# A change to a kernel

A Trainium2 kernel in Tile. Each change is traced through the code before it is run; then its result is given, and at the end why.

## The inputs

From the reference program:

~~~python
kernel_name = 'mk_conv_attn_hybrid_d4_conv_nhwc96_1f976d'
~~~

The reference program's inputs, by name, type and shape:

~~~text
x: float32 [4, 64, 64, 96]
L0_conv_in_proj_w: float32 [384, 96]
L0_conv_conv_w: float32 [192, 1, 3, 3]
L0_conv_conv_b: float32 [192]
L0_conv_x_proj_weight: float32 [4, 38, 192]
L0_conv_dt_projs_weight: float32 [4, 192, 6]
L0_conv_dt_projs_bias: float32 [4, 192]
L0_conv_A_logs: float32 [768, 16]
L0_conv_Ds: float32 [768]
L0_conv_out_norm_w: float32 [192]
L0_conv_out_norm_b: float32 [192]
L0_conv_out_proj_w: float32 [96, 192]
L1_conv_in_proj_w: float32 [768, 192]
L1_conv_conv_w: float32 [384, 1, 3, 3]
L1_conv_conv_b: float32 [384]
L1_conv_x_proj_w: float32 [4, 44, 384]
L1_conv_dt_w: float32 [4, 384, 12]
L1_conv_dt_b: float32 [4, 384]
L1_conv_A_logs: float32 [1536, 16]
L1_conv_Ds: float32 [1536]
L1_conv_out_norm_w: float32 [384]
L1_conv_out_norm_b: float32 [384]
L1_conv_out_proj_w: float32 [192, 384]
L2_attn_Wqkv: float32 [96, 288]
L2_attn_bqkv: float32 [288]
L2_attn_Wff: float32 [96, 96]
L2_attn_bff: float32 [96]
L2_ffn_W1: float32 [384, 96]
L2_ffn_b1: float32 [384]
L2_ffn_W2: float32 [96, 384]
L2_ffn_b2: float32 [96]
L3_attn_Wqkv: float32 [96, 288]
L3_attn_bqkv: float32 [288]
L3_attn_Wff: float32 [96, 96]
L3_attn_bff: float32 [96]
L3_ffn_W1: float32 [384, 96]
L3_ffn_b1: float32 [384]
L3_ffn_W2: float32 [96, 384]
L3_ffn_b2: float32 [96]
~~~

## The kernel

This version passes the check below. Parts that the changes do not touch are left out, as marked.

~~~python
from contextlib import ExitStack
from itertools import count
import concourse.bass as bass
import concourse.tile as tile
from concourse import mybir
F32 = mybir.dt.float32
F16 = mybir.dt.float16
F8 = mybir.dt.float8e5
AF = mybir.ActivationFunctionType
ALU = mybir.AluOpType
AX = mybir.AxisListType
PSUM = bass.MemoryType.PSUM
DRAM = bass.MemoryType.DRAM
ET = mybir.EngineType
IN_ORDER = {ET.PE, ET.DVE, ET.Activation, ET.Pool}
NB, HH, WW, CH = 4, 64, 64, 96
LTOK = HH * WW
WF = WW // 2 + 1
NST = 16
# ... lines 20 to 26 stand in the diff
        self.pre = pre
        self.NI, self.PI, self.KI = NI, P // NI, KI
        self.DI = C * self.PI
        self.NR, self.L, self.nat = NR, NR * 64, nat
        self.R, self.M = R, R + 2 * NST
        self.parts = parts
        self.rows = [(sum(rows[:i]), n) for i, n in enumerate(rows)]
        self.segs = [(sum(segs[:i]), n) for i, n in enumerate(segs)]
        self.eps = eps
CFG0 = Cfg("l0", 2, 1, HH, 0, 6, [(0, 32), (32, 64)], [8] * 8, [512] * 8, 1e-5)
CFG1 = Cfg("l1", 1, 2, WF, 1, 12, [(0, WF)], [8, 8, 6, 6, 5], [512, 512, 384, 384, 320], 1e-5)
def spread(flat, n, inner):
    return flat.rearrange("p (r i) -> p i r", i=inner)
class Env:
    def __init__(self, tc, psum, wide=1):
        self.tc, self.nc, self.psum, self.wide = tc, tc.nc, psum, wide
        self.plain = tc.nc.vector if wide > 1 else tc.nc.gpsimd
        self.later, self.queue, self.done = [], [], {None}
        self.key = self.task = self.wants = None
    def defer(self, fn):
        self.later.append(fn)
    def pool(self, name):
        return self.tc.tile_pool(name=name, bufs=1, reuse_waits="tile")
    def add(self, key, task):
        self.queue.append((key, task))
    def flush(self):
        later, self.later = self.later, []
        for fn in later:
            fn()
    def step(self, kind):
        self.flush()
        if self.task is None:
            if not self.queue:
                return False
            self.key, self.task = self.queue.pop(0)
# ... lines 62 to 64 left out
        try:
            self.wants = next(self.task)
        except StopIteration:
            assert not self.later
            self.done.add(self.key)
            self.task = self.wants = None
# ... lines 71 to 74 left out
    def finish(self):
        while self.task is not None or self.queue:
            self.step(self.wants)
def together(tasks, width):
    tasks, active = list(tasks), []
    while tasks or active:
        while tasks and len(active) < width:
            active.append(tasks.pop(0))
        for task in list(active):
            try:
                yield next(task)
            except StopIteration:
                active.remove(task)
class Inputs:
    def __init__(self, blk, sp, xf, chunks, half, nm, w):
        self.blk, self.sp, self.xf, self.half, self.nm, self.w = blk, sp, xf, half, nm, w
        self.todo = [
            (c, r, n) for c in chunks for p0, p1 in blk.cfg.parts for r, n in blk.rows_of(p0, p1, half == 0)
        ]
        self.ahead, self.wi = [], {}
        for _ in range(2):
            self.load()
    def load(self):
        if not self.todo:
            return
        sp, cfg, nc = self.sp, self.blk.cfg, self.blk.nc
        c, r, n = self.todo.pop(0)
        if c not in self.wi:
            t = sp.tile([CH, cfg.KI, 2, cfg.PI], F32, name=f"{cfg.pre}_wi_{self.nm}_{c}", tag=f"wi{self.w}", bufs=2)
            nc.sync.dma_start(out=t, in_=self.blk.w["inw"][:, :, :, c, :])
# ... lines 105 to 109 left out
        self.ahead.append((self.wi[c], x))
    def take(self):
        self.load()
        return self.ahead.pop(0)
class Block:
    def __init__(self, tc, pool, cfg, w, ident, dram):
        self.tc, self.nc, self.cfg, self.dram, self.w = tc, tc.nc, cfg, dram, w
        self.ident = ident
        nc = tc.nc
        def load(name, shape, src=None):
            t = pool.tile(list(shape), F32, name=f"{cfg.pre}_{name}", tag=f"{cfg.pre}{name}")
            nc.sync.dma_start(out=t, in_=w[name] if src is None else src)
            return t
        self.xpw = load("xpw", (P, C, 4, cfg.NI * cfg.M))
        self.dtw = load("dtw", (cfg.NI * cfg.M, 4, C * P))
        self.dtb = load("dtb", (P, C, 4))
        self.conv_b = load("conv_b", (P, C))
        self.lnw = load("lnw", (P, C))
        self.lnb = load("lnb", (P, C))
        self.mean_w = load("mean_w", (P, P))
        self.A = load("alog", (P, C, 4, NST))
        nc.scalar.activation(self.A, self.A, AF.Exp)
        nc.vector.tensor_scalar(self.A, self.A, -1.0, None, ALU.mult)
        self.eps = pool.tile([P, 1], F32, name=cfg.pre + "_eps", tag=cfg.pre + "eps")
        nc.vector.memset(self.eps, cfg.eps)
        self.skip = pool.tile([P, C, P], F32, name=cfg.pre + "_skip", tag=cfg.pre + "skip")
        self.diag = dram.tile([P, C, 9, P], F32, name=cfg.pre + "_diagd", tag=cfg.pre + "diagd")
        with tc.tile_pool(name=cfg.pre + "ini", bufs=1) as ip:
            ds = ip.tile([P, C, 4], F32, name=cfg.pre + "_ds", tag="ds")
            nc.sync.dma_start(out=ds, in_=w["ds"])
            dsum = ip.tile([P, C], F32, name=cfg.pre + "_dsum", tag="dsum")
            nc.vector.tensor_reduce(dsum, ds, AX.X, ALU.add)
            convw = self.convw = pool.tile([P, C, 9], F32, name=cfg.pre + "_convw", tag=cfg.pre + "convw")
            nc.sync.dma_start(out=convw, in_=w["conv_w"])
            for c in range(C):
                nc.vector.tensor_scalar(self.skip[:, c, :], ident, dsum[:, c : c + 1], None, ALU.mult)
                diag = ip.tile([P, 9, P], F32, name=f"{cfg.pre}_diag{c}", tag="diag", bufs=2)
                for t in range(9):
                    nc.vector.tensor_scalar(diag[:, t, :], ident, convw[:, c, t : t + 1], None, ALU.mult)
                nc.sync.dma_start(out=self.diag[:, c], in_=diag)
    def dram_tile(self, name, shape, g, bufs=NB):
        pre = self.cfg.pre
        return self.dram.tile(list(shape), F32, name=f"{pre}_{name}_{g}", tag=f"{pre}{name}", bufs=bufs)
    def in_proj(self, out, wi, half, xin, n):
        cfg = self.cfg
# ... lines 155 to 165 left out
    def rows_of(self, p0, p1, halo):
        cfg = self.cfg
# ... lines 168 to 170 left out
        blocks = [(r, min(8, hi - r)) for r in range(lo, hi, 8)]
        if blocks[-1][1] < 4 and len(blocks) > 1:
# ... lines 173 to 175 left out
            blocks = [(lo + sum(sizes[:i]), s) for i, s in enumerate(sizes)]
# ... lines 177 to 184 left out
    def project(self, E, g, io):
        nc, cfg = self.nc, self.cfg
        NR, xf, W = cfg.NR, io["xf"], min(E.wide, C)
        io["u"] = u = [self.dram_tile(f"u{j}", (P, C, cfg.L), g) for j in range(2)]
        PR = max(b - a for a, b in cfg.parts)
        def chunk(sp, inputs, c, w):
# ... lines 191 to 194 left out
            for p0, p1 in cfg.parts:
# ... lines 196 to 208 left out
                yield from self.visits(E, inputs, self.rows_of(p0, p1, True), 0, nm, to_pad)
# ... lines 210 to 215 left out
                for t in range(9 if vector else 0):
# ... lines 217 to 220 left out
                    if t == 0:
                        yield
                        nc.vector.tensor_scalar(o, v, k, self.conv_b[:, c : c + 1], ALU.mult, ALU.add)
                    else:
                        nc.vector.scalar_tensor_tensor(o, v, k, o, ALU.mult, ALU.add)
                    yield
                for r, n in cfg.rows:
# ... lines 228 to 245 left out
                if W == 1:
# ... lines 247 to 249 left out
                if W == 1:
                    yield from self.flip_part(sp, g, c, p0, p1, uh, u[1 - cfg.nat])
        with E.pool(f"{cfg.pre}pj{g}") as sp:
            if W == 1:
# ... lines 254 to 256 left out
                for c in range(C):
                    yield from chunk(sp, inputs, c, 0)
                return
            yield from together([chunk(sp, Inputs(self, sp, xf, [c], 0, g, c), c, c) for c in range(C)], W)
            nc.scalar.preload_act_table_set(EXP_LN)
    def flip_part(self, sp, g, c, p0, p1, uh, out):
        nc, cfg = self.nc, self.cfg
        pr, PR = p1 - p0, max(b - a for a, b in cfg.parts)
        ut = sp.tile([P, 64, PR], F32, name=f"ut_{cfg.pre}_{g}_{c}_{p0}", tag="h0", bufs=2)
        for w in range(0, 64, 8):
            yield LATE
# ... lines 268 to 274 left out
    def flip(self, E, g, io):
        cfg = self.cfg
        PR = max(b - a for a, b in cfg.parts)
        todo = [(c, p0, p1) for c in range(C) for p0, p1 in cfg.parts]
        with E.pool(f"{cfg.pre}fl{g}") as sp:
            def load(c, p0, p1):
                uh = sp.tile([P, PR * 64], F32, name=f"fl_{cfg.pre}_{g}_{c}_{p0}", tag="fl", bufs=2)
                n = (p1 - p0) * 64
                self.nc.sync.dma_start(out=uh[:, :n], in_=io["u"][cfg.nat][:, c, p0 * 64 : p1 * 64])
                return uh
            nxt = load(*todo[0])
            for _ in range(8):
                yield
            for n, (c, p0, p1) in enumerate(todo):
                uh, nxt = nxt, load(*todo[n + 1]) if n + 1 < len(todo) else None
                yield from self.flip_part(sp, g, c, p0, p1, uh, io["u"][1 - cfg.nat])
        yield
    def gate(self, E, g, io):
        nc, cfg = self.nc, self.cfg
        io["gz"] = gz = self.dram_tile("gz", (P, C, cfg.L), g)
        PR = max(b - a for a, b in cfg.parts)
        with E.pool(f"{cfg.pre}gt{g}") as sp:
            inputs = Inputs(self, sp, io["xf"], range(C), 1, g, 0)
            for _ in range(8):
                yield
            for c in range(C):
                for p0, p1 in cfg.parts:
                    nm, pr = f"{cfg.pre}_{g}_{c}_{p0}", p1 - p0
                    zh = sp.tile([P, PR * 64], F32, name=f"zh_{nm}", tag="h0", bufs=2)
                    def to_z(r, n, pz):
                        nc.scalar.copy(zh[:, (r - p0) * 64 : (r - p0 + n) * 64], pz[:, : n * 64])
                    yield from self.visits(E, inputs, self.rows_of(p0, p1, False), 1, nm, to_z)
                    yield BURST
                    nc.scalar.activation(zh[:, : pr * 64], zh[:, : pr * 64], AF.Silu)
# ... lines 309 to 321 stand in the diff
                yt = sp.tile([P, 2, 2, C * P], F32, name=f"yt_{nm}", tag=f"yt{b % W}", bufs=2)
                nc.sync.dma_start(
                    out=yt[: n * 64, 0], in_=yn[:, r * 64 : (r + n) * 64, :].rearrange("k t c -> t k c")
                )
                for m in range(n):
                    nc.sync.dma_start(out=yt[m * 64 : (m + 1) * 64, 1], in_=yo[r + m])
                ut = sp.tile([P, C, P], F32, name=f"ut_{nm}", tag=f"ut{b % W}", bufs=2)
# ... lines 329 to 336 stand in the diff
                for b, (r, nr) in blocks:
                    n = nr * 64
                    nm = f"{cfg.pre}_{g}_{r}"
                    z = sp.tile([P, C, 512], F32, name=f"zb_{nm}", tag=f"zb{w}")
                    nc.sync.dma_start(out=z[:, :, :n], in_=gz[:, :, r * 64 : r * 64 + n])
                    y = sp.tile([P, C, 512], F32, name=f"yb_{nm}", tag=f"yb{w}")
                    for i in range(0, nr, 2):
                        m = min(2, nr - i) * 64
                        yt, ut = nxt
                        more = next(todo, None)
                        nxt = load(*more) if more else None
# ... lines 348 to 353 left out
                        for c in range(C):
                            for k in range(4):
                                nc.tensor.matmul(
                                    ps[:, c, :m],
                                    yt[:m, k // 2, k % 2, c * P : (c + 1) * P],
                                    self.ident[:m, :m],
# ... lines 360 to 390 left out
                    for c in range(C if W == 1 else 0):
# ... lines 392 to 394 left out
                        nc.vector.tensor_tensor(y[:, c, :n], pz[:, :n], z[:, c, :n], ALU.mult)
                    if W > 1:
                        yield LATE
                    for c in range(C if W > 1 else 0):
                        nc.vector.scalar_tensor_tensor(
                            y[:, c, :n], y[:, c, :n], self.lnb[:, c : c + 1], z[:, c, :n], ALU.add, ALU.mult
                        )
                    yield
# ... lines 403 to 410 stand in the diff
        self.k, self.a, self.S, self.first, self.last = k, a, S, first, last
        self.rev = k >= 2
        self.nm = f"{self.cfg.pre}_{ph.g}_{k}_{a}"
# ... lines 414 to 425 stand in the diff
    nc = tc.nc
    NBK = SM // P
    NQ = NST // 4
    sp = ctx.enter_context(tc.tile_pool(name="scan", bufs=1))
    ps = ctx.enter_context(tc.tile_pool(name="scanps", bufs=1, space=PSUM))
# ... lines 431 to 439 stand in the diff
        z.u = sp.tile([P, C, SM], F32, name=f"us_{z.nm}", tag="us")
        nc.sync.dma_start(out=z.u[:, :, : z.S], in_=z.ph.io["u"][z.k % 2][:, :, z.a : z.a + z.S])
    def prepare(z):
        blk, cfg, k, S, nm = z.blk, z.cfg, z.k, z.S, z.nm
        rows = cfg.NI * cfg.M
        def room():
            return ps.tile([P, 512], F32, name=f"pp_{nm}", tag="pp")
        z.xd = blk.dram_tile("xd", (rows, SM), nm, bufs=4)
        if z.u is None:
# ... lines 449 to 454 left out
        for c in range(C):
            nc.tensor.matmul(px[:rows, :S], blk.xpw[:, c, k, :], u[:, c, :S], start=(c == 0), stop=(c == C - 1))
# ... lines 457 to 459 left out
        nc.scalar.copy(xs[:rows, :S], px[:rows, :S])
        nc.sync.dma_start(out=z.xd[:, :S], in_=xs[:rows, :S])
        yield
        z.delta = sp.tile([P, C, SM], F32, name=f"delta_{nm}", tag="delta", bufs=2)
        for c in range(C):
            pd = room()
            nc.tensor.matmul(pd[:, :S], blk.dtw[:, k, c * P : (c + 1) * P], xs[:rows, :S], start=True, stop=True)
            yield
            yield
            nc.scalar.activation(z.delta[:, c, :S], pd[:, :S], AF.Identity, bias=blk.dtb[:, c, k : k + 1])
# ... lines 470 to 476 left out
        pbv = pb[:, : NBK * rows].rearrange("p (b m) -> p b m", b=NBK)
        for i, (t, n) in enumerate(z.blocks):
            nc.tensor.transpose(pbv[:n, i, :], xs[:rows, t : t + n], ident[:rows, :rows])
        z.bt = sp.tile([P, NBK, rows], F32, name=f"bt_{nm}", tag=f"bt{cfg.pre}", bufs=2)
# ... lines 481 to 489 left out
        if z.after and z.after.ph.needs[z.after.k % 2] in E.done:
            load_u(z.after)
        yield
        z.dut = sp.tile([P, NBK, C, P], F32, name=f"dut_{nm}", tag="dut", bufs=2)
        for c in range(C):
            pt = room().rearrange("p (b d) -> p b d", b=NBK)
            for i, (t, n) in enumerate(z.blocks):
                nc.tensor.transpose(pt[:n, i, :], z.du[:, c, t : t + n], ident)
# ... lines 498 to 500 left out
    def broadcast(z, n, many, what):
        cfg, S = z.cfg, z.S
        NI, PI = cfg.NI, cfg.PI
        t = sp.tile([P, many, SM], F32, name=f"bc{what}_{z.nm}_{n}", tag=f"bc{what}", bufs=2)
        for i in range(NI):
            r = i * cfg.M + cfg.R + what * NST + n
            nc.sync.dma_start(
                out=t[i * PI : (i + 1) * PI, :, :S],
                in_=z.xd[r : r + many, :S].rearrange("(o n) l -> o n l", o=1).to_broadcast([PI, many, S]),
# ... lines 510 to 515 left out
    def make_bx(z, q):
        NI, PI, M, R = z.cfg.NI, z.cfg.PI, z.cfg.M, z.cfg.R
        for j in range(2):
            t = sp.tile([P, NBK, C, P], F32, name=f"bx_{z.nm}_{q}_{j}", tag="bx", bufs=4)
            z.bx[q, j] = t
            for b, (_, n) in enumerate(z.blocks):
                for i in range(NI):
                    m = i * M + R + 4 * q + j
                    ch = slice(i * PI, (i + 1) * PI)
# ... lines 525 to 528 left out
    class Pieces:
        def __init__(self, z, q, halves):
            self.gen, self.halves = make_bx(z, q), halves
            self.left = 2 * z.cfg.NI * len(z.blocks)
        def take(self, skip=False):
# ... lines 534 to 536 left out
            for _ in range(n):
                next(self.gen, None)
    def drain(gen):
        for _ in gen:
            pass
    turn = count()
    def room(st, j):
        return ps.tile([P, 512], F32, name=f"ab_{st.nm}_{j}", tag=f"ab{next(turn) % 3}")
# ... lines 545 to 560 left out
    def front_b(st):
        S = st.z.S
# ... lines 563 to 595 left out
    def multiply(st):
        z = st.z
        m, n = 4 - len(st.kept), 4 * st.q
# ... lines 599 to 605 left out
    def accumulate(st, hc, first=False, last=False):
        z = st.z
        if first:
            z.acc[st.c] = ps.tile([P, 512], F32, name=f"acc_{z.nm}_{st.c}", tag=f"acc{st.c}").rearrange(
                "p (b d) -> p b d", b=NBK
            )
        blocks = list(enumerate(z.blocks))
        for b, (t, m) in blocks[:: -1 if last else 1]:
            nc.tensor.matmul(
                z.acc[st.c][:m, b, :],
                hc[:, t : t + m],
                ident,
                start=(first and b == 0),
# ... lines 619 to 621 left out
    def add_rest(st):
        m = 4 - len(st.kept)
        for j in range(m):
            accumulate(st, st.h[:, j], last=(st.q == NQ - 1 and j == m - 1))
    def add_kept(st, j):
        accumulate(st, st.hk[j], first=(st.q == 0 and j == 0))
    def open_segment(z, before):
        if z.first:
# ... lines 630 to 634 left out
    def close_chunk(st):
        z, c = st.z, st.c
        y = sp.tile([P, NBK, P], F32, name=f"y_{st.nm}", tag="y", bufs=2)
        for lo, hi, n in z.runs:
            nc.scalar.copy(y[:n, lo:hi], z.acc[c][:n, lo:hi])
            t = z.a + lo * P
            nc.sync.dma_start(
                out=z.ph.io["y"][z.k % 2][z.k // 2, t : t + (hi - lo) * n, c * P : (c + 1) * P].rearrange(
# ... lines 643 to 646 left out
    steps = [Step(z, q, c) for z in segs for q in range(NQ) for c in range(C)]
    none = iter(())
    with tc.manual_schedule(engines=IN_ORDER):
        drain(prepare(segs[0]))
        drain(make_bx(segs[0], 0))
        fetch_b(segs[0], 0)
        fetch_c(segs[0], 0)
# ... lines 654 to 658 left out
        before = older = None
        more, pgen, pwants, at, due = Pieces(segs[0], 1, 4), none, None, 0, 0.0
        def prepare_more(kind):
# ... lines 662 to 664 left out
            pwants = next(pgen, LATE)
            return True
        def slot(kind, hold=False):
# ... lines 668 to 672 left out
            due = min(due + st.z.ph.rate / 3, 3.0)
            for _ in range(min(int(due), 1 + (due >= 2.0))):
                due -= E.step(kind)
        def burst():
            if BURST in (pwants, E.wants):
                E.flush()
            if pwants is BURST:
                return prepare_more(BURST)
            if E.wants is BURST:
# ... lines 682 to 684 left out
        for i, st in enumerate(steps):
            z, q, c, S = st.z, st.q, st.c, st.z.S
            nxt = steps[i + 1] if i + 1 < len(steps) else None
            if q == 0 and c == 0:
                after = z.after
                fresh = at == 0 or z.ph is not segs[at - 1].ph
                if fresh:
                    z.ph.io["y"] = [z.blk.dram_tile(f"y{j}", (2, z.cfg.L, C * P), z.ph.g) for j in range(2)]
                open_segment(z, segs[at - 1] if at else None)
                if after:
                    E.require(after.ph.needs[after.k % 2])
                pgen, pwants = prepare(after) if after else none, None
                at += 1
# ... lines 698 to 703 stand in the diff
                elif after:
                    drain(pgen)
                    more = Pieces(after, 0, 4)
                    fetch_b(after, 0)
            if c == 1:
                if q + 1 < NQ:
                    fetch_c(z, q + 1)
                elif after:
                    fetch_c(after, 0)
            if older:
                add_rest(older)
            if before and 3 in before.kept:
# ... lines 716 to 749 left out
            if 3 in st.kept:
                multiply_kept(st, 3)
            more.take(skip=long and c == C - 1)
            slot(LATE)
            older, before = before, st
        multiply(before)
        if 3 in before.kept:
# ... lines 757 to 761 left out
def normalized(E, ins, grp, eps, g, images, out, dram):
    nc = E.nc
    xn = dram.tile([CH, len(images), LTOK], F32, name=f"xn_{g}", tag="xn", bufs=NB)
    out["xf"] = xn
    bufs = 3 if E.wide == 1 else 16
    with E.pool(f"gn{g}") as sp:
        kept = {}
        def load(b, q):
            if E.wide > 1 and (b, q) in kept:
                return kept[b, q]
            x = sp.tile([CH, 512], F32, name=f"gx{int((b, q) in kept)}_{b}_{q}", tag="gx", bufs=bufs)
            nc.sync.dma_start(out=x, in_=ins["xT"][b, :, q * 512 : (q + 1) * 512])
            kept[b, q] = x
            return x
        if E.wide > 1:
            for b in images:
                for q in range(8):
                    load(b, q)
        yield
        for i, b in enumerate(images):
            st = sp.tile([CH, 8, 6], F32, name=f"gst_{b}", tag="gst", bufs=2)
            for q in range(8):
                x = load(b, q)
# ... lines 785 to 796 left out
            nc.vector.scalar_tensor_tensor(dv, dv, dv, mv[:, 1:2], ALU.mult, ALU.add)
# ... lines 798 to 804 left out
            for q in range(8):
                x = load(b, q)
                yield LATE
# ... lines 808 to 810 left out
def out0(images, ins, x0):
    def task(E, blk, sp, wo, y, r, nr, w):
# ... lines 813 to 835 left out
def out1(att, b):
    def task(E, blk, sp, wo, y, r, nr, w):
        nc = E.nc
        a = sp.tile([HH, 8, 2 * CH], F32, name=f"ab_{b}_{r}", tag=f"ab{w}")
        for i0 in range(0, nr, 2):
            m = min(2, nr - i0)
            po = E.psum(f"po1_{b}_{r}_{i0}")[:HH, : 4 * CH].rearrange("p (k c) -> p k c", k=2)
            for i in range(m):
                if i:
                    yield
                for c in range(C):
                    nc.tensor.matmul(
                        po[:, i, :],
                        y[:, c, (i0 + i) * HH : (i0 + i + 1) * HH],
                        wo[:, c, :],
                        start=(c == 0),
                        stop=(c == C - 1),
                    )
            E.defer(lambda i0=i0, m=m, po=po: nc.scalar.copy(a[:, i0 : i0 + m, :], po[:, :m, :]))
            yield
        nc.sync.dma_start(out=att[:, r : r + nr, :], in_=a[:, :nr, :])
    return task
def fourier(E, cst, x, b, dram, out):
    nc = E.nc
    xf = dram.tile([CH, 2, WF * HH], F32, name=f"xf_{b}", tag="xf", bufs=NB)
    out["xf"] = xf
    G = 12
    with E.pool(f"ff{b}") as sp:
        fw = sp.tile([WW, 2, WF], F32, name=f"fw_{b}", tag="fw")
        nc.sync.dma_start(out=fw, in_=cst["fw"])
        fh = sp.tile([2 * HH, 2 * HH], F32, name=f"fh_{b}", tag="fh")
        nc.sync.dma_start(out=fh, in_=cst["fh"])
        z = sp.tile([2 * HH, WF, CH], F32, name=f"z_{b}", tag="z")
        def load(c0):
            t = sp.tile([WW, HH, G], F32, name=f"xw_{b}_{c0}", tag="xw", bufs=2)
            nc.sync.dma_start(out=t, in_=x.rearrange("(h w) c -> w h c", w=WW)[:, :, c0 : c0 + G])
            return t
        nxt = load(0)
        for _ in range(6):
            yield
        for c0 in range(0, CH, G):
            xw, nxt = nxt, load(c0 + G) if c0 + G < CH else None
            pz = E.psum(f"pfz_{b}_{c0}")[:, : G * WF].rearrange("p (c k) -> p c k", c=G)
            for i in range(G):
                for r in range(2):
                    nc.tensor.matmul(
                        pz[r * HH : (r + 1) * HH, i, :], xw[:, :, i], fw[:, r, :], start=True, stop=True
# ... lines 883 to 889 left out
        for k0 in range(0, WF, 4):
            nk = min(4, WF - k0)
# ... lines 892 to 895 left out
            def put(k0=k0, nk=nk, px=px):
                xo = sp.tile([CH, 2, 4, HH], F32, name=f"xo_{b}_{k0}", tag="xo", bufs=2)
                nc.scalar.copy(xo[:, :, :nk, :], px[:CH, :nk].rearrange("p k r h -> p r k h"))
                nc.sync.dma_start(
                    out=xf[:, :, k0 * HH : (k0 + nk) * HH], in_=xo[:, :, :nk, :].rearrange("p r k h -> p r (k h)")
                )
            E.defer(put)
            yield
        yield
def inverse(E, cst, att, x, b, x1):
    nc = E.nc
    G, HC, WP = 32, 16, 64
    W = min(E.wide, CH // G)
    xs, xd = (t.rearrange("(h w) c -> w h c", w=WW) for t in (x, x1))
    with E.pool(f"fi{b}") as sp:
        ih = sp.tile([2 * HH, 2, HH], F32, name=f"ih_{b}", tag="ih")
# ... lines 912 to 914 left out
        def load(c0):
            a = sp.tile([2 * HH, WP, G], F32, name=f"at_{b}_{c0}", tag="at", bufs=max(W, 2))
            nc.gpsimd.memset(a[:, WF:, :], 0.0)
            for r in range(2):
                nc.sync.dma_start(
                    out=a[r * HH : (r + 1) * HH, :WF, :], in_=att[:, :, r * CH + c0 : r * CH + c0 + G]
                )
            return a
        def channels(c0, a, w):
            v = sp.tile([2 * WP, G, HH], F32, name=f"v_{b}_{c0}", tag=f"v{w}")
# ... lines 925 to 935 left out
            for h0 in range(0, HH, 2 * HC):
                xr = sp.tile([2 * WW, HC, G], F32, name=f"xr1_{b}_{c0}_{h0}", tag=f"xr{w}", bufs=2)
                po = E.psum(f"pio_{b}_{c0}_{h0}").rearrange("p (h c) -> p h c", h=HC)
                halves = [
                    (slice(k * WW, (k + 1) * WW), slice(h0 + k * HC, h0 + (k + 1) * HC)) for k in range(2)
# ... lines 941 to 947 left out
                nc.vector.tensor_tensor(xr, xr, po, ALU.add)
                for p, h in halves:
                    nc.sync.dma_start(out=xd[:, h, c0 : c0 + G], in_=xr[p])
        if W > 1:
            loads = [load(c0) for c0 in range(0, CH, G)]
            yield from together([channels(w * G, a, w) for w, a in enumerate(loads)], W)
        else:
            nxt = load(0)
            for _ in range(6):
                yield
            for c0 in range(0, CH, G):
                a, nxt = nxt, load(c0 + G) if c0 + G < CH else None
# ... lines 960 to 966 stand in the diff
        eps = sp.tile([P, 1], F32, name=f"tk_eps_{b}", tag="eps")
        nc.vector.memset(eps, 1e-5)
        mask = sp.tile([CH, CH], F32, name=f"tk_mask_{b}", tag="mask")
        nc.sync.dma_start(out=mask, in_=consts["head_mask"])
        xn = sp.tile([P, NT, A], F32, name=f"xn_{b}", tag="xn")
        if W == 1:
            id16 = sp.tile([P, P], F16, name=f"id16_{b}", tag="id16")
            nc.scalar.copy(id16, ident)
        nc.gpsimd.memset(xn[:, :, CH:A], 1.0)
        def weights(ly):
# ... lines 977 to 1006 stand in the diff
                t0, v = part
                for t in ts:
                    nc.scalar.activation(xn[:, t0 + t, :CH], xn[:, t0 + t, :CH], AF.Copy, scale=v[:, t : t + 1])
            n = NT // Q
            for i in range(n + 2):
                yield LATE
                if 1 <= i <= n:
                    nc.vector.tensor_reduce(parts[i - 1][1], sq, AX.X, ALU.add)
                if i < n:
# ... lines 1016 to 1018 left out
                    parts.append((t0, v))
                    xs, xq = x[:, t0 : t0 + Q, :], xn[:, t0 : t0 + Q, :CH]
                    nc.vector.tensor_reduce(m, xs, AX.X, ALU.add)
                    nc.vector.scalar_tensor_tensor(
                        xq,
                        m.rearrange("p (t o) -> p t o", o=1).to_broadcast([P, Q, CH]),
# ... lines 1025 to 1027 left out
                        ALU.add,
                    )
                if i >= 2:
                    scale(parts[i - 2], range(4, Q))
# ... lines 1032 to 1037 left out
                if i >= 1:
                    v = parts[i - 1][1]
                    nc.scalar.activation(v, v, AF.Ln, bias=eps, scale=1.0 / CH)
                    nc.scalar.activation(v, v, AF.Exp, scale=-0.5)
                    scale(parts[i - 1], range(4))
        def layer_norm(nm, p):
            t0, w = p * Q, p % W
            yield LATE
# ... lines 1046 to 1048 left out
            nc.vector.tensor_reduce(m, xs, AX.X, ALU.add)
            nc.vector.tensor_scalar(m, m, 1.0 / CH, None, ALU.mult)
            nc.vector.tensor_tensor(
                xq, xs, m.rearrange("p (t o) -> p t o", o=1).to_broadcast([P, Q, CH]), ALU.subtract
# ... lines 1053 to 1056 left out
            yield LATE
            nc.vector.tensor_reduce(v, sq, AX.X, ALU.add)
# ... lines 1059 to 1065 left out
        def small(rows, lhs, rhs, name, into):
            pw = E.psum(name)[:rows, : rhs.shape[1]]
            nc.tensor.matmul(pw, lhs, rhs, start=True, stop=True)
            E.defer(lambda: into(pw))
        def attend(nm, g, w, wo):
            pt = E.psum(f"pt_{nm}_{g}")[:A]
            for i in range(4):
                nc.tensor.transpose(pt[:, i * P : (i + 1) * P], xn[:, g * 4 + i, :], ident)
            xt = sp.tile([A, 512], F32, name=f"xt_{nm}_{g}", tag=f"xt{w}", bufs=1 + (W == 1))
# ... lines 1075 to 1077 left out
            for i in range(4):
                nc.tensor.matmul(po[:, i, :], xt[:, i * P : (i + 1) * P], wo, start=True, stop=True)
            xs = x[:, g * 4 : g * 4 + 4, :]
            yield
            E.defer(lambda: nc.vector.tensor_tensor(xs, xs, po, ALU.add))
            yield
        def feed(nm, g, w, q):
            pt = E.psum(f"ptf_{nm}_{g}")[:CH]
            for i in range(4):
                nc.tensor.transpose(pt[:, i * P : (i + 1) * P], xn[:, g * 4 + i, :CH], ident)
            x8 = sp.tile([CH, 512], F8, name=f"x8_{nm}_{g}", tag=f"x8{w}", bufs=1 + (W == 1))
            E.defer(lambda: nc.vector.tensor_copy(x8, pt, saturate=False))
            yield
            h16 = sp.tile([P, 3, 512], F16, name=f"h16_{nm}_{g}", tag=f"h16{w}")
            h8 = sp.tile([P, 3, 512], F8, name=f"h8_{nm}_{g}", tag=f"h8{w}")
            for j in range(3):
                ph = E.psum(f"ph_{nm}_{g}_{j}")
                nc.tensor.matmul(ph, q["w1"][:, j * P : (j + 1) * P], x8, start=True, stop=True)
                E.defer(lambda j=j, ph=ph: nc.scalar.copy(h16[:, j, :], ph))
                if W > 1:
                    yield LATE if j == 2 else None
# ... lines 1099 to 1101 left out
                nc.scalar.activation(h16[:, j, :], h16[:, j, :], AF.Relu, bias=q["b1"][:, j : j + 1])
# ... lines 1103 to 1105 left out
                E.defer(lambda j=j, pr=pr: nc.vector.tensor_copy(h8[:, j, :], pr, saturate=False))
                yield
            if W > 1:
                for j in range(3):
                    nc.vector.tensor_scalar(
                        h16[:, j, :], h16[:, j, :], q["b1"][:, j : j + 1], 0.0, ALU.add, ALU.max
                    )
                nc.vector.tensor_copy(h8, h16, saturate=False)
            yield
            po = E.psum(f"pfo_{nm}_{g}")[:, : 4 * CH].rearrange("p (t c) -> p t c", t=4)
            for i in range(4):
                for j in range(3):
                    nc.tensor.matmul(
                        po[:, i, :],
                        h8[:, j, i * P : (i + 1) * P],
                        q["w2"][:, j, :],
# ... lines 1122 to 1127 left out
            yield LATE
            E.plain.tensor_tensor(
                y16, y16, q["b2"].rearrange("p (o c) -> p o c", o=1).to_broadcast([P, 4, CH]), ALU.add
            )
            xs = x[:, g * 4 : g * 4 + 4, :]
            E.plain.tensor_tensor(xs, xs, y16, ALU.add)
        def part(ly, p, wo, q):
            nm, w = f"{b}_{ly}", p % W
            groups = range(p * Q // 4, (p + 1) * Q // 4)
            for g in groups:
                yield from attend(nm, g, w, wo)
            yield from layer_norm(nm + "f", p)
            for g in groups:
                yield from feed(nm, g, w, q)
            if ly == 2:
                yield from layer_norm(f"{b}_3a", p)
            else:
                t = slice(p * Q, (p + 1) * Q)
                nc.sync.dma_start(out=out[b].rearrange("(p t) c -> p t c", t=NT)[:, t], in_=x[:, t])
        parts = range(NT // Q)
        if W > 1:
            yield from together([layer_norm(f"{b}_2a", p) for p in parts], W)
# ... lines 1150 to 1157 stand in the diff
                yield from norm_all(nm + "a")
            pg = E.psum(f"pg_{nm}")[:A, :A]
            for t in range(NT):
                nc.tensor.matmul(pg, xn[:, t, :], xn[:, t, :], start=(t == 0), stop=(t == NT - 1))
                if t % 4 == 3:
                    yield
            gs = sp.tile([A, A], F32, name=f"gs_{nm}", tag="gs")
            nc.scalar.copy(gs, pg)
            yield
# ... lines 1167 to 1175 left out
            wo = sp.tile([A, CH], F32, name=f"wo_{nm}", tag="wo")
            small(A, q["wqt"], pw, f"pe_{nm}", lambda t: nc.vector.tensor_tensor(wo, t, q["bff"], ALU.add))
            yield
            if W > 1:
                yield from together([part(ly, p, wo, q) for p in parts], W)
                continue
            for g in range(NT // 4):
                yield from attend(nm, g, 0, wo)
            yield from norm_all(nm + "f")
            for g in range(NT // 4):
                yield from feed(nm, g, 0, q)
        if W == 1:
            nc.sync.dma_start(out=out[b].rearrange("(p t) c -> p t c", t=NT), in_=x)
        yield
def build(tc, ins, consts, out):
    nc = tc.nc
    with ExitStack() as ctx:
        cp = ctx.enter_context(tc.tile_pool(name="const", bufs=1))
        dram = ctx.enter_context(tc.tile_pool(name="dram", bufs=1, space=DRAM))
        nc.scalar.preload_act_table_set(EXP_LN)
        ident = cp.tile([P, P], F32, name="ident", tag="ident")
        nc.sync.dma_start(out=ident, in_=consts["ident"])
        grp = cp.tile([CH, CH], F32, name="grp", tag="grp")
        nc.sync.dma_start(out=grp, in_=consts["group"])
        geps = cp.tile([P, 1], F32, name="geps", tag="geps")
        nc.vector.memset(geps, 1e-5)
        pairs = [dict(images=range(2 * g, 2 * g + 2)) for g in range(2)]
        def begin0(E, g):
            io = pairs[g]
            yield from normalized(E, ins, grp, geps, g, io["images"], io, dram)
            yield from blk[0].project(E, g, io)
        def alone(ctx, task, arg):
            ps = ctx.enter_context(tc.tile_pool(name="aloneps", bufs=8, space=PSUM))
            E = Env(tc, lambda name: ps.tile([P, 512], F32, name=name, tag="ps"), wide=4)
            E.add(None, task(E, arg))
            return E
        head = ctx.enter_context(ExitStack())
        begin = alone(head, begin0, 0)
        begin.step(None)
        blk = [
            Block(tc, cp, cfg, {k[3:]: v for k, v in ins.items() if k.startswith(cfg.pre)}, ident, dram)
            for cfg in (CFG0, CFG1)
        ]
# ... lines 1219 to 1224 stand in the diff
            yield from blk[0].gate(E, g, pairs[g])
        def end0(E, g):
            io = pairs[g]
            put = out0(io["images"], ins, x0)
            yield from blk[0].gated(
                E, g, io, lambda E, *a: put(E, blk[0], *a)
            )
            yield
        def begin1(E, b):
            io = single[b]
# ... lines 1235 to 1255 stand in the diff
            [(end1, 1)],
            [(end1, 2)],
        ]
        begin.finish()
        head.close()
# ... lines 1261 to 1268 stand in the diff
def _constants(np):
    n, k = np.arange(WW), np.arange(WF)
    aw = 2 * np.pi * (np.outer(n, k) % WW) / WW
    cw, sw = np.cos(aw), np.sin(aw)
    sw[:, 0] = sw[:, WF - 1] = 0.0
    ah = 2 * np.pi * (np.outer(n, n) % HH) / HH
    ch, sh = np.cos(ah), np.sin(ah)
    rw, rh = 1 / np.sqrt(WW), 1 / np.sqrt(HH)
    fold = np.where((k == 0) | (k == WF - 1), 1.0, 2.0)[:, None]
    g = np.arange(CH)
    c = {
        "ident": np.eye(128),
# ... lines 1281 to 1285 left out
        "iw": np.concatenate([v for m in (cw, -sw) for v in (m.T * fold * rw, np.zeros((WW - WF, WW)))]),
    }
    return {k: np.ascontiguousarray(v, np.float32) for k, v in c.items()}
def _block_inputs(np, cfg, g):
    NI, PI, M, R = cfg.NI, cfg.PI, cfg.M, cfg.R
    def chan(v):
        v = v.reshape((C, PI) + v.shape[1:])
        v = v.transpose((1, 0) + tuple(range(2, v.ndim)))
        return np.concatenate([v] * NI)
    def dirs(v):
        v = v.reshape((4, cfg.DI) + v.shape[1:])
        return chan(v.transpose((1, 0) + tuple(range(2, v.ndim))))
    inw = g["in_proj_w"].reshape(2, C, PI, CH, cfg.KI).transpose(3, 4, 0, 1, 2)
# ... lines 1299 to 1301 left out
    for i in range(NI):
        half = slice(i * PI, (i + 1) * PI)
# ... lines 1304 to 1306 left out
    wo = g["out_proj_w"]
    if cfg.KI == 2:
        wo = wo.reshape(CH, 2, cfg.DI).transpose(1, 0, 2).reshape(2 * CH, cfg.DI)
# ... lines 1310 to 1312 left out
    return {
# ... lines 1314 to 1321 left out
        "wo": chan(wo.T),
# ... lines 1323 to 1326 left out
def kernel(**inputs):
    import numpy as np
    import concourse.bacc as bacc
    from concourse.bass_utils import run_bass_kernel_spmd
    a = {k: np.asarray(v) for k, v in inputs.items()}
    data = {
        "x": a["x"].reshape(NB, LTOK, CH),
        "xT": a["x"].reshape(NB, LTOK, CH).transpose(0, 2, 1),
    }
    for cfg, pre, names in (
        (CFG0, "L0_conv_", ("x_proj_weight", "dt_projs_weight", "dt_projs_bias")),
        (CFG1, "L1_conv_", ("x_proj_w", "dt_w", "dt_b")),
    ):
        g = {k[len(pre) :]: v for k, v in a.items() if k.startswith(pre)}
        g.update({new: g[old] for new, old in zip(("x_proj", "dt_w", "dt_b"), names)})
        data.update({f"{cfg.pre}_{k}": v for k, v in _block_inputs(np, cfg, g).items()})
    for ly in (2, 3):
        at, ff = f"L{ly}_attn_", f"L{ly}_ffn_"
        data[f"l{ly}_wqkv"] = np.concatenate([a[at + "Wqkv"], a[at + "bqkv"][None]])
        data[f"l{ly}_wff"] = a[at + "Wff"]
        data[f"l{ly}_wqt"] = data[f"l{ly}_wqkv"][:, :CH].T
        data[f"l{ly}_bff"] = np.concatenate([np.zeros((CH, CH), np.float32), a[at + "bff"][None]])
        data[f"l{ly}_w1"] = a[ff + "W1"].T
        data[f"l{ly}_b1"] = a[ff + "b1"].reshape(3, 128).T
        data[f"l{ly}_w2"] = a[ff + "W2"].T.reshape(3, 128, CH).transpose(1, 0, 2)
        data[f"l{ly}_b2"] = a[ff + "b2"][None]
    nc = bacc.Bacc("TRN2", target_bir_lowering=False, num_devices=1)
    arrays, ins, consts = {}, {}, {}
    for into, group in ((ins, data), (consts, _constants(np))):
        for name, v in group.items():
            v = np.ascontiguousarray(v)
            arrays[f"in_{name}"] = v
            into[name] = nc.dram_tensor(
                f"in_{name}", v.shape, mybir.dt.from_np(v.dtype), kind="ExternalInput"
            ).ap()
    out = nc.dram_tensor("out_0", (NB, LTOK, CH), F32, kind="ExternalOutput").ap()
    with tile.TileContext(nc) as tc:
        build(tc, ins, consts, out)
    r = run_bass_kernel_spmd(nc, [arrays], core_ids=[0])
    return r.results[0]["out_0"].reshape(NB, HH, WW, CH)
~~~

## The check

Each version is built for the chip and then run in the instruction-level simulator with its race detector on. The run must end, and the outputs must be finite and agree with the reference within bounds. A version can fail by a data race, a semaphore race, a deadlock, NaN or inf, wrong values, a read of memory that it has not written, or a refusal by the build. The simulator fills memory that was never written with NaN and refuses most reads of bytes that still belong to an earlier tile. Tile gives a tile its slot at its first write; tiles of one tag take their slots in the order in which the code first writes them, while other ready work may be reordered; a deadlock over slots is found when the kernel is built. The race detector takes semaphore waits and drains, with what follows from them, as order. Queue order serves between TensorE's matmuls and transposes, except in the row-tile case below; on another engine it does not order a compute instruction's write after an earlier compute instruction's read, whatever the distance. It also counts as data races, when nothing orders them, two engines on one PSUM bank and 32-partition quadrant, reads included; two matmuls from different row tiles of one tiling mode into one bank and quadrant; and two Pool instructions in which different Q7 cores both read or both write the same 16 partitions, the cores being counted from each operand's start partition. A wait on an engine's compute instruction covers its earlier compute instructions. Most reads of SBUF or PSUM bytes last written under another tensor's name are refused, padding included.

## Change 1, to the kernel above

~~~diff
--- before.py
+++ after.py
@@ -20,7 +20,7 @@
 C, P = 3, 128
 SM = 512
 LATE, BURST = "late", "burst"
-RATES = [1.6, 2.35, 2.85, 2.85, 2.85, 2.85]
+RATES = [1.6, 2.35, 2.95, 2.95, 2.95, 3.1]
 EXP_LN = "natural_log_exp_and_others"
 class Cfg:
     def __init__(self, pre, NI, KI, NR, nat, R, parts, rows, segs, eps):
@@ -309,13 +309,14 @@
                     nc.scalar.preload_act_table_set(EXP_LN)
                     nc.sync.dma_start(out=gz[:, c, p0 * 64 : p1 * 64], in_=zh[:, : pr * 64])
                     yield
-    def gated(self, E, g, io, out_proj):
+    def gated(self, E, g, io, out_proj, part=slice(None)):
         nc, cfg = self.nc, self.cfg
         W = min(E.wide, 3)
         yn, yo = io["y"][cfg.nat], io["y"][1 - cfg.nat].rearrange("k (w r) c -> r w k c", r=cfg.NR)
         u, gz = io["u"][cfg.nat], io["gz"]
-        with E.pool(f"{cfg.pre}nm{g}") as sp:
-            wo = sp.tile([P, C, self.w["wo"].shape[2]], F32, name=f"{cfg.pre}_wo_{g}", tag="wo")
+        first = list(enumerate(cfg.rows))[part][0][0]
+        with E.pool(f"{cfg.pre}nm{g}_{first}") as sp:
+            wo = sp.tile([P, C, self.w["wo"].shape[2]], F32, name=f"{cfg.pre}_wo_{g}_{first}", tag="wo")
             nc.sync.dma_start(out=wo, in_=self.w["wo"])
             def load(b, i, r, n):
                 nm = f"{cfg.pre}_{g}_{r}"
@@ -329,8 +330,10 @@
                 nc.sync.dma_start(out=ut[:, :, : n * 64], in_=u[:, :, r * 64 : (r + n) * 64])
                 return yt, ut
             def worker(w):
-                blocks = list(enumerate(cfg.rows))[w::W]
+                blocks = list(enumerate(cfg.rows))[part][w::W]
                 todo = iter([(b, i, r + i, min(2, n - i)) for b, (r, n) in blocks for i in range(0, n, 2)])
+                if not blocks:
+                    return
                 nxt = load(*next(todo))
                 for _ in range(9 if W == 1 else 3):
                     yield
@@ -403,8 +406,9 @@
                     yield from out_proj(E, sp, wo, y, r, nr, w)
             yield from together([worker(w) for w in range(W)], W)
 class Phase:
-    def __init__(self, blk, g, io, needs, side, rate):
+    def __init__(self, blk, g, io, needs, side, rate, order=(0, 2, 1, 3), parts=None):
         self.blk, self.g, self.io, self.needs, self.side, self.rate = blk, g, io, needs, side, rate
+        self.order, self.parts = order, parts
 class Seg:
     def __init__(self, ph, k, a, S, first, last):
         self.ph, self.blk, self.cfg = ph, ph.blk, ph.blk.cfg
@@ -414,12 +418,12 @@
         self.blocks = [(t, min(P, S - t)) for t in range(0, S, P)]
         full = S // P
         self.runs = [(0, full, P)] + ([(full, full + 1, S % P)] if S % P else [])
-        self.bx, self.b, self.c, self.acc, self.u, self.after = {}, {}, {}, {}, None, None
+        self.bx, self.b, self.c, self.acc, self.u, self.after, self.task = {}, {}, {}, {}, None, None, None
 class Step:
     def __init__(self, z, q, c):
         self.z, self.q, self.c = z, q, c
         self.nm = f"{z.nm}_{q}_{c}"
-        self.kept = (0, 3) if (C * q + c) % 2 else (0,)
+        self.kept = (0, 3) if (C * q + c) % (2 * z.cfg.KI) == 1 else (0,)
         self.hk = {}
         self.px, self.ay = {}, {}
 def scans(tc, ctx, phases, ident):
@@ -431,9 +435,12 @@
     E = Env(tc, lambda name: ps.tile([P, 512], F32, name=name, tag="ms"))
     segs = []
     for ph in phases:
-        for k in (0, 2, 1, 3):
+        for k in ph.order:
             order = ph.blk.cfg.segs[::-1] if k >= 2 else ph.blk.cfg.segs
             segs += [Seg(ph, k, a, S, i == 0, i == len(order) - 1) for i, (a, S) in enumerate(order)]
+            if ph.parts and k == ph.order[-1]:
+                for i, z in enumerate(segs[1 - len(order) : -1]):
+                    z.task = (ph.parts, i)
     for z, after in zip(segs, segs[1:]):
         z.after = after
     def load_u(z):
@@ -698,6 +705,9 @@
             if fresh and q == 0 and c == C - 1:
                 for fn, arg in z.ph.side:
                     E.add((fn, arg), fn(E, arg))
+            if z.task and q == 0 and c == C - 1:
+                fn, arg = z.task
+                E.add(z.task, fn(E, arg))
             if c == 0:
                 if q + 1 < NQ:
                     fetch_b(z, q + 1)
@@ -960,7 +970,30 @@
                 yield from channels(c0, a, 0)
         yield
 NT = LTOK // P
-def tokens(E, ins, consts, ident, x1, b, out):
+def quantized(E, cp, ins, quant):
+    nc = E.nc
+    shapes = (("w1", [CH, 4 * CH]), ("w2", [P, 3, CH]), ("b1", [P, 3]), ("b2", [P, CH]))
+    with E.pool("qw") as sp:
+        loaded = []
+        for ly in (2, 3):
+            for name, shape in shapes:
+                t = sp.tile(shape, F32, name=f"{name}_{ly}", tag=f"{name}{ly}")
+                src = ins[f"l{ly}_{name}"]
+                nc.sync.dma_start(out=t, in_=src.to_broadcast([P, CH]) if name == "b2" else src)
+                loaded.append((ly, name, shape, t))
+        for _ in range(6):
+            yield
+        for ly, name, shape, t in loaded:
+            keep = cp if name in ("w1", "w2") else sp
+            r = keep.tile(shape, F8, name=f"q{name}_{ly}", tag=f"q{name}{ly}")
+            yield LATE
+            nc.vector.tensor_copy(r, t, saturate=False)
+            if keep is sp:
+                r, q = cp.tile(shape, F32, name=f"k{name}_{ly}", tag=f"k{name}{ly}"), r
+                nc.vector.tensor_copy(r, q)
+            quant[ly][name] = r
+    yield
+def tokens(E, ins, consts, ident, x1, b, out, quant):
     nc = E.nc
     A, Q, W = CH + 1, 8, E.wide
     with E.pool(f"tk{b}") as sp:
@@ -977,30 +1010,17 @@
             nm, w, bufs = f"{b}_{ly}", {}, min(W, 2)
             for name, shape in (
                 ("wqkv", [A, 3 * CH]), ("wqt", [CH, A]), ("wff", [CH, CH]), ("bff", [A, CH]),
-                ("w1", [CH, 4 * CH]), ("w2", [P, 3, CH]), ("b1", [P, 3]), ("b2", [P, CH]),
             ):
                 t = w[name] = sp.tile(shape, F32, name=f"{name}_{nm}", tag=name, bufs=bufs)
-                src = ins[f"l{ly}_{name}"]
-                nc.sync.dma_start(out=t, in_=src.to_broadcast([P, CH]) if name == "b2" else src)
-            yield w
-            for name in ("w1", "w2", "b1", "b2"):
-                t = w[name]
-                r = sp.tile(list(t.shape), F8, name=f"q{name}_{nm}", tag=f"q{name}", bufs=bufs)
-                yield LATE
-                nc.vector.tensor_copy(r, t, saturate=False)
-                if name in ("b1", "b2"):
-                    nc.vector.tensor_copy(t, r)
-                else:
-                    w[name] = r
-        loads = [weights(ly) for ly in (2, 3)]
-        ws = [next(loads[0])] + ([next(loads[1])] if W > 1 else [])
+                nc.sync.dma_start(out=t, in_=ins[f"l{ly}_{name}"])
+            w.update(quant[ly])
+            return w
+        ws = [weights(ly) for ly in ((2, 3) if W > 1 else (2,))]
         yield
         x = sp.tile([P, NT, CH], F32, name=f"tok_{b}", tag="tok")
         nc.sync.dma_start(out=x, in_=x1.rearrange("(p t) c -> p t c", t=NT))
-        yield
-        yield
-        for load in loads[: len(ws)]:
-            yield from load
+        for _ in range(6 if W == 1 else 2):
+            yield
         def norm_all(nm):
             parts = []
             def scale(part, ts):
@@ -1150,8 +1170,7 @@
         for ly in (2, 3):
             nm = f"{b}_{ly}"
             if len(ws) < ly - 1:
-                ws.append(next(loads[1]))
-                yield from loads[1]
+                ws.append(weights(3))
             q = ws[ly - 2]
             wq = q["wqkv"]
             if W == 1:
@@ -1219,6 +1238,9 @@
         x0 = [dram.tile([LTOK, CH], F32, name=f"x0_{b}", tag=f"x0_{b}") for b in range(NB)]
         x1 = [dram.tile([LTOK, CH], F32, name=f"x1_{b}", tag=f"x1_{b}") for b in range(NB)]
         single = [dict() for _ in range(NB)]
+        quant = {2: {}, 3: {}}
+        def quant0(E, g):
+            yield from quantized(E, cp, ins, quant)
         def flip0(E, g):
             yield from blk[0].flip(E, g, pairs[g])
         def gate0(E, g):
@@ -1235,21 +1257,23 @@
             yield from fourier(E, consts, x0[b], b, dram, io)
             yield from blk[1].project(E, b, io)
             yield from blk[1].gate(E, b, io)
+        atts = [dram.tile([HH, WF, 2 * CH], F32, name=f"att_{b}", tag=f"att{b}") for b in range(NB)]
+        def norm1(E, b, part):
+            put = out1(atts[b], b)
+            yield from blk[1].gated(E, b, single[b], lambda E, *a: put(E, blk[1], *a), part)
+            yield
+        def last1(E, i):
+            yield from norm1(E, NB - 1, slice(i, i + 1))
         def end1(E, b):
-            io = single[b]
-            att = dram.tile([HH, WF, 2 * CH], F32, name=f"att_{b}", tag="att", bufs=NB)
-            put = out1(att, b)
-            yield from blk[1].gated(
-                E, b, io, lambda E, *a: put(E, blk[1], *a)
-            )
-            yield
-            rest = tokens(E, ins, consts, ident, x1[b], b, out)
+            att = atts[b]
+            yield from norm1(E, b, slice(len(CFG1.rows) - 2 if b == NB - 1 else 0, None))
+            rest = tokens(E, ins, consts, ident, x1[b], b, out, quant)
             if E.wide > 1:
                 yield next(rest)
             yield from inverse(E, consts, att, x0[b], b, x1[b])
             yield from rest
         sides = [
-            [(flip0, 0), (begin0, 1), (gate0, 0), (gate0, 1)],
+            [(flip0, 0), (begin0, 1), (gate0, 0), (gate0, 1), (quant0, 0)],
             [(end0, 0), (begin1, 0), (begin1, 1)],
             [(end0, 1), (begin1, 2), (begin1, 3)],
             [(end1, 0)],
@@ -1261,8 +1285,12 @@
         needs = [[None, (flip0, 0)], [(begin0, 1)] * 2]
         with ExitStack() as inner:
             phases = [Phase(blk[0], g, pairs[g], needs[g], sides[g], RATES[g]) for g in range(2)] + [
-                Phase(blk[1], b, single[b], [(begin1, b)] * 2, sides[2 + b], RATES[2 + b]) for b in range(NB)
+                Phase(blk[1], b, single[b], [(begin1, b)] * 2, sides[2 + b], RATES[2 + b]) for b in range(NB - 1)
             ]
+            b = NB - 1
+            phases.append(
+                Phase(blk[1], b, single[b], [(begin1, b)] * 2, sides[2 + b], RATES[2 + b], (0, 2, 3, 1), last1)
+            )
             scans(tc, inner, phases, ident)
         with ExitStack() as tail:
             alone(tail, end1, 3).finish()
~~~

### Trace

1. Hunks in diff order.
 - `RATES`: pacing numbers for phases 2 to 5.
 - `gated`: new `part` and `first`; pool and `wo` names gain `_{first}`; the blocks are sliced and an empty worker returns early.
 - `Phase` and `Seg`: `order`, `parts`, `task`.
 - `Step.kept`: modulus `2 * z.cfg.KI`.
 - `scans`: segments follow `ph.order`; tasks go on some segments and are queued at `q == 0 and c == C - 1`.
 - `quantized`: new side task; pool `qw`, F8 and F32 tiles in `cp`, dict `quant`.
 - `tokens`: `weights` becomes a plain function, and the quantization leaves it.
 - `build`: `quant0`, `atts`, `norm1`, `last1`, `end1`, and the last phase with order (0, 2, 3, 1).

2. `RATES`. It feeds `due = min(due + st.z.ph.rate / 3, 3.0)`, capped by `1 + (due >= 2.0)`. At 3.1 a slot adds 1.03. Only the number of side steps per slot changes. Needed results remain guarded by `E.require(after.ph.needs[after.k % 2])`. Closed.

3. `gated` slicing. Row counts for CFG1 are [8, 8, 6, 6, 5], so enumerated blocks are (0,(0,8)), (1,(8,8)), (2,(16,6)), (3,(22,6)), (4,(28,5)). `slice(None)` gives `first` 0; `slice(1, 2)` gives 1; `slice(3, None)` gives 3. The `b` values stay absolute.
 In the tail W is 3: worker 0 gets b=3, worker 1 gets b=4, worker 2 gets none. Does `next(todo)` raise StopIteration inside a generator for worker 2? `if not blocks: return` precedes it, and the function contains `yield`, so `together` sees a normal end. Tags `yt{b % W}` are yt0 and yt1, matching workers 0 and 1, so no two workers share a slot set. With W = 1 all tags are index 0 and one worker runs.

4. `kept`. For KI=1 the test is `% 2 == 1`, as before. For KI=2 the indices 0..11 with two kept entries are 1, 5 and 9; the rest have `(0,)`. What if a step that formerly kept 3 no longer does, for example index 11 (q=3, c=2)? `m = 4 - len(st.kept)` becomes 3, and `add_rest` sends j = 0, 1, 2 with `last` at j=2 when q is 3. Index 10 already took this form. All four states still enter the accumulator: one kept, three rest. The opening matmul is still `add_kept(st, 0)` with `st.q == 0 and j == 0`, so the bank's bits are cleared once per group.
 New is a run of neighbouring steps without entry 3 (2, 3, 4). The uses shown, among them `if before and 3 in before.kept` and `if 3 in st.kept`, test each step separately. The bodies of `front_b` and `multiply` are left out, so their slot counts cannot be traced; no printed line depends on alternation.

5. Last phase's order. k runs 0, 2, 3, 1. k=2 ends on segment 0 (S=512), k=3 starts on the 320 segment, k=3 ends on 512, k=1 starts on 512. The jump 512 to 320 is new. `load_u` writes `z.u[:, :, : z.S]`, the projection reads `u[:, c, :S]`, and `Pieces` counts with `len(z.blocks)` = 3 for 320, so all are taken from the segment itself. The state restarts through `if z.first`, true at each direction's first segment. Two reversed directions now follow each other; `first` separates them.

6. Which segments get a task? `segs[1 - len(order) : -1]` with five is `segs[-4:-1]`, run just after k=1 is appended: segments 1, 2, 3 with i = 0, 1, 2. So part i starts during segment i+1.
 What does part i read? `nat` is 1, so `yn` is y[1], holding k=1 at [0] and k=3 at [1]; `yo` is y[0], holding k=0 and k=2. With k=1 last, y[0] and y[1][1] are complete. y[1][0] is needed only for rows of part i: offsets 0..511, 512..1023, 1024..1407, exactly segment i of [512, 512, 384, 384, 320]. The old order ending on k=3 would not have allowed it; the new one does.

7. Does the trace reach the read before the last `close_chunk` of segment i? The step (q=3, c=2) is `before` at the next segment's c=0 and `older` at c=1, where `add_rest(older)` finishes it. The task is added at c=2. The exact call of `close_chunk` is left out, but `fresh` sides are added at the same c=2, and `end0` there reads the preceding phase's complete `y`; the segment boundary has the same pipeline distance. Moreover `load` runs only at a later `slot`. Tile then orders the DRAM read after the store, which also satisfies the Trainium skill's DMA page: a dependent DMA must wait for the first one's completion semaphore.

8. Coverage of `att`. `last1` writes rows 0..7, 8..15, 16..21 in the scan context; `end1(3)` with `slice(3, None)` writes 22..32. That is all 33. `atts` has one tag per image and is created before either user. `inverse` reads in `end1(3)` after `norm1` finishes. Are the scan's queued tasks finished before the tail? The final lines of `scans` are left out; (end1, 2) already had to end there, and the three tasks sit behind it in the same FIFO.

9. `quantized`. Tags in `qw`: w12, w22, b12, b22, w13, w23, b13, b23, plus qb12 and the like; all distinct. Each F32 tile is filled by DMA before `nc.vector.tensor_copy(r, t, saturate=False)`. For b1 and b2, `r, q = cp.tile(...), r` evaluates the right side first, so q is the written F8 tile and r the new F32 one. `tensor_copy(r, q)` writes it. The w1 and w2 results stay F8 in `cp`, the dtype the feed matmuls used before. The b2 source is broadcast to [P, CH] as its tile shape asks.
 Placing `cp` tiles while other pools are open is already done by `Block`, inside its `ini` pool.

10. Is `quant[ly]` filled when `w.update(quant[ly])` runs? `(quant0, 0)` is last in sides[0]; the queue pops from the front, and `(end1, 0)` is added in phase 2, after both (begin1, 0) and the entries before it. So the dict is full before any `tokens`. An empty dict would have been a KeyError at `q["w1"]`.

11. `weights` as a function: no `yield` remains, it returns `w`. For W=1, `ws.append(weights(3))` rewrites tags wqkv, wqt, wff, bff with bufs=1. Readers of layer 2, including the deferred `wo` addition with `bff`, were issued many steps earlier, since `step` flushes first. The reload cannot wait on something issued after it. Later readers wait on the DMA. In the tail bufs is 2 and two layers load at once.
 For W>1 the first yield of `tokens` still follows the weight loads, so `yield next(rest)` opens `tk` before `fi` as before.

12. Space. `cp` gains 384 + 288 + 12 + 384 bytes per layer, about 2.1 KiB in all; each narrow `tk` pool loses 3,084 F32 bytes plus its F8 copies. `qw` needs about 6.2 KiB in phase 0. The total cannot be formed from the printed lines; space is an unresolved risk.

13. Weighing. No fault followed from the steps. The riskiest new access is the early read of `yn` by `last1`; it closes on the order (0, 2, 3, 1) with `z.task` one segment late. What remains is space or slot order in left-out lines. The forecast is a pass.

Verdict before the run: it passes the check (chance of passing: 80 in 100).

### Result

The version passed the check. It also gave the right result on a Trainium2 chip.

## Why change 1 passed

A near version produced NaN or inf:

~~~text
NonfiniteError: l1_y0_3_94820 has 18432 nan elements, 37.5%
~~~

From that version to this one:

~~~diff
--- before.py
+++ after.py
@@ -21,5 +21,5 @@
 SM = 512
 LATE, BURST = "late", "burst"
-RATES = [1.6, 2.35, 2.9, 2.9, 2.9, 3.2]
+RATES = [1.6, 2.35, 2.95, 2.95, 2.95, 3.1]
 EXP_LN = "natural_log_exp_and_others"
 class Cfg:
@@ -1290,5 +1290,5 @@
             b = NB - 1
             phases.append(
-                Phase(blk[1], b, single[b], [(begin1, b)] * 2, sides[2 + b], RATES[2 + b], (1, 3, 2, 0), last1)
+                Phase(blk[1], b, single[b], [(begin1, b)] * 2, sides[2 + b], RATES[2 + b], (0, 2, 3, 1), last1)
             )
             scans(tc, inner, phases, ident)
~~~

The delicate place is `last1`, which reads `y` while the last direction is still being written. For CFG1 `nat` is 1, so `yn` is `y[1]` (k=1 and k=3), read as the contiguous rows of one part. `yo` is `y[0]` (k=0 and k=2), read through `"k (w r) c -> r w k c"`: each `yo[r + m]` strides the whole length, 64 positions 33 apart.

The rule, from the code, is that only a forward direction stored in `y[1]` may still be running. The order `(0, 2, 3, 1)` satisfies it: `y[0]` and `y[1][1]` are complete, and segment i of k=1 supplies exactly the rows of part i.

The near version ended on k=0 with `(1, 3, 2, 0)`. After its 512-token segment, only positions 33w + r below 512 of `y[0][0]` existed: w = 0 to 15 for r = 0 to 7. One `yo[r + m]` holds 64 × 2 × 384 = 49,152 values; 48 × 384 = 18,432 were unwritten, which is 37.5%, the message's figures for `l1_y0_3`. The `RATES` difference only changes pacing and cannot supply segments that are not yet computed.

The trace in hindsight. Step 6 decided it, with the right cause: it separated `yn` from `yo` and saw that `y[0]` must be complete. Step 10 is false in "`(end1, 0)` is added in phase 2": `sides[2 + b]` gives phase index 2 the entries (end0, 1), (begin1, 2), (begin1, 3), and (end1, 0) is in `sides[3]`. Its conclusion holds, since that is later still. The result settles the space doubt of step 12 and the left-out bodies behind step 4. Step 7 rested on the left-out call of `close_chunk`, and step 8 on the left-out end of `scans`; both are settled for this schedule by the pass.

To carry over. When a consumer is started before its producer's last pass ends, check for each view it reads whether it is contiguous or strided across the whole buffer, and which pass must be last for the unfinished part to lie outside that read.
